# A change to a kernel

A Trainium2 kernel in raw Bass. Each change is traced through the code before it is run; then its result is given, and at the end why.

## The kernel

This version passes the check below. Parts that the changes do not touch are left out, as marked.

~~~python
from contextlib import ExitStack
import concourse.bass as bass
from concourse import mybir
import numpy as np
P = 128
ALU = mybir.AluOpType
ACT = mybir.ActivationFunctionType
AX = mybir.AxisListType
F32 = mybir.dt.float32
BF16 = mybir.dt.bfloat16
I32 = mybir.dt.int32
EPS = 1e-5
FAR = 1.0e30
SKIP = float(1 << 20)
CUTOFF = 5.0
# ... lines 16 to 23 stand in the diff
    SPECIES = table.shape[0]
    DC = D // P
    HD = 32
    HPC = P // HD
# ... lines 28 to 33 stand in the diff
    REST_P = REST // REST_J
    assert REST_P * REST_J == REST and REST_P % 16 == 0 and REST_P <= P and G % 2 == 0
    EB = 2 * P
    B = -(-E // EB)
    T = 2 * B
    FULL_T, REST_E = divmod(E, P)
    assert T == FULL_T + 1 and B % 2 == 1 and T <= P
    ctx = ExitStack()
    def sb(name, shape, dt=F32):
        return ctx.enter_context(nc.sbuf_tensor(name, shape, dt))
    def sem(name):
        return ctx.enter_context(nc.semaphore(name))
    def sems(name):
        return [sem(f"{name}{i}") for i in range(2)]
    ps = ctx.enter_context(nc.psum_tensor("ps", [P, 8, 512], F32))
    def bank(k):
        return ps[:, k, :].rearrange("p (c n) -> p c n", c=2)
    ident = sb("ident", [P, P])
    ones_mean = sb("ones_mean", [P, P])
# ... lines 53 to 58 stand in the diff
    wc_mean = sb("wc_mean", [P, 2 * DC])
    w_mix = sb("w_mix", [P, DC, D])
# ... lines 61 to 67 left out
    wd = sb("wd", [RBF + 1, D])
# ... lines 69 to 71 left out
    rows_i = sb("rows_i", [T, 3, P], I32)
    rows_f = sb("rows_f", [T, 4, P])
    cols = sb("cols", [P, 4, T])
# ... lines 75 to 100 stand in the diff
    same = sb("same", [P, 2, EB])
    neg = sb("neg", [P, 2, EB])
# ... lines 103 to 108 left out
    atT = sb("atT", [RBF + 1, EB])
    emb = sb("emb", [P, 2, EB])
# ... lines 111 to 117 stand in the diff
    ev = sb("ev", [P, 2, EB])
    den = sb("den", [P, 2, 2, EB])
    num = sb("num", [P, 2, 2, EB])
    agg = sb("agg", [P, 2, 2, EB])
    rd = sb("rd", [P, 2, 2, HPC])
    rdx = sb("rdx", [P, 2, 2, P])
# ... lines 124 to 137 stand in the diff
    s_pad = sem("pads_set")
    s_const = sem("constants_set")
# ... lines 140 to 150 left out
    s_echain = sem("edge_arithmetic")
    s_idx = sem("edge_indices_ready")
    s_hs = sem("constants_cleared")
    s_wsum = sem("weight_sums")
# ... lines 155 to 175 stand in the diff
    s_w1 = sem("node_weights_landed")
# ... lines 177 to 183 stand in the diff
    e_hot = sem("onehot_ready")
    e_same = sem("same_receiver_ready")
    e_neg = sem("restart_offset_ready")
# ... lines 187 to 197 left out
    e_atp = sem("attributes_transposed")
# ... lines 199 to 201 left out
    e_wdp = sem("filter_product")
    e_msg = sem("messages_ready")
# ... lines 204 to 210 stand in the diff
    e_ev = sem("weighted_values_ready")
    e_den = sem("denominator_ready")
    e_num = sem("numerator_ready")
    e_agg = sem("aggregate_ready")
    e_denp = sem("denominator_columns")
    e_rd = sem("reciprocal_ready")
# ... lines 217 to 220 left out
    e_z = sem("edge_z_ready")
    e_zp = sem("edge_z_transposed")
# ... lines 223 to 236 stand in the diff
    o_steps = out[0:(G - 1) * STEP, :].rearrange("(g p j) d -> g p (j d)", p=P, j=ROWS)
    x_rest = x[(G - 1) * STEP:N, :].rearrange("(p j) d -> p (j d)", j=REST_J)
    o_rest = out[(G - 1) * STEP:N, :].rearrange("(p j) d -> p (j d)", j=REST_J)
    attr_blocks = attr[0:(B - 1) * EB, :].rearrange("(b t p) r -> b p t r", t=2, p=P)
    ntype_rows = ntype.rearrange("(n a) -> n a", a=1)
    def cut_to(g_last, np_, nj):
        return (REST_P, REST_J) if g_last else (np_, nj)
    def own(eng, passed):
        eng.sem_inc(passed, 1)
    @block.sync
    def _(sp):
        with nc.allow_non_contiguous_dma(reason="bias columns, once"):
# ... lines 249 to 256 stand in the diff
                n = a.shape[0]
                full = n // P
                sp.dma_start(rows_i[0:full, k, :], a[0:full * P].rearrange("(t p) -> t p", p=P)).then_inc(s_rows, 16)
                sp.dma_start(rows_i[full:full + 1, k, 0:n - full * P],
                             a[full * P:n].rearrange("(t p) -> t p", t=1)).then_inc(s_rows, 16)
            sp.dma_start(rows_f[0:FULL_T, 3, :], weight[0:FULL_T * P].rearrange("(t p) -> t p", p=P)).then_inc(s_rows, 16)
            sp.dma_start(rows_f[FULL_T:FULL_T + 1, 3, 0:REST_E],
                         weight[FULL_T * P:E].rearrange("(t p) -> t p", t=1)).then_inc(s_rows, 16)
            sp.dma_start(w_raw[:, 0:3 * DC, :], w_qkv.rearrange("(c p) n -> p c n", p=P)).then_inc(s_w, 16)
            sp.dma_start(w_raw[:, 3 * DC:, :], w_ff.rearrange("(c p) n -> p c n", p=P)).then_inc(s_w, 16)
            sp.dma_start(bff_col[:], b_ff.rearrange("(c p) -> p c", p=P)).then_inc(s_w, 16)
            sp.dma_start(bqkv[:], b_qkv.rearrange("(c p) -> p c", p=P)).then_inc(s_w, 16)
# ... lines 269 to 295 stand in the diff
        load_attr(0, 0)
        load_attr(0, 1)
        with sp.Fori(1, (B - 1) // 2) as h:
            for par in range(2):
                load_attr(h, par)
        sp.wait_ge(e_atc, 3 * (B - 2))
        e0 = (B - 1) * EB
        sp.dma_start(at[:, 0, 0, :], attr[e0:e0 + P, :]).then_inc(e_at[0], 16)
        sp.dma_start(at[0:REST_E, 0, 1, :], attr[e0 + P:E, :]).then_inc(e_at[0], 16)
        for par in range(2):
            sp.wait_ge(n_out[par], 16 * (G // 2))
    @block.gpsimd
    def _(pool):
# ... lines 309 to 311 left out
        pool.memset(ident[:], 0.0).then_inc(s_pad, 1)
        pool.memset(neg_half[:], -0.5).then_inc(s_const, 1)
        pool.memset(ones_mean[:], 1.0 / D).then_inc(s_const, 1)
        pool.wait_ge(s_pad, 1)
# ... lines 316 to 374 stand in the diff
        def gathers(h, par):
            b = 2 * h + par
# ... lines 377 to 436 stand in the diff
            pool.tensor_copy(idx_b[:, 2, 2 * par:2 * par + 2], idx[:, b, 4:6]).then_inc(e_sci, 1)
        def scatter(h, par):
            b = 2 * h + par
            pool.wait_ge(e_sci, b + 1)
            pool.wait_ge(e_oe, 2 * (b + 1))
            own(pool, s_pool_passed)
            for t in range(2):
                pool.indirect_dma_start(out, bass.IndirectOffsetOnAxis(idx_b[:, 2, 2 * par + t:2 * par + t + 1], 0), oe[:, par, t, :], None,
# ... lines 445 to 472 stand in the diff
            pool.wait_ge(n_out[par], 16 * (G // 2))
        edge(0, 0, one=False, two=False)
        edge(0, 1, two=False)
        for par in range(2):
            edge(1, par)
        with pool.Fori(2, (B - 1) // 2) as h:
            for par in range(2):
                edge(h, par)
        L = (B - 1) // 2
        edge(L, 0, ahead=False)
        edge(L, 1, now=False, ahead=False)
        edge(L + 1, 0, now=False, ahead=False, one=False)
        pool.wait_ge(e_sc[0], 16 * 2 * (L + 1))
        pool.wait_ge(e_sc[1], 16 * 2 * L)
    @block.tensor
    def _(pe):
        mm = pe.matmul
# ... lines 490 to 503 left out
        def z_transposes(h, par, np_=P, nj=ROWS):
# ... lines 505 to 512 left out
        def z_product(h, par, np_=P, nj=ROWS):
# ... lines 514 to 528 left out
        def node(h, par, last=False):
            hn, pn = back(h, par, -1)
            if last:
                z_transposes(hn, pn, REST_P, REST_J)
            else:
                z_transposes(hn, pn)
            z_product(h, par)
        node(0, 1)
        for par in range(2):
# ... lines 538 to 543 left out
        def project(out_bank, weights, moving, done):
            for c in range(2):
                for k in range(DC):
                    last = mm(bank(out_bank)[:, c, :], wT[:, k, weights + c * P:weights + (c + 1) * P], moving[:, k, :],
                              start=k == 0, stop=k == DC - 1)
            last.then_inc(done, 1)
        def edge(h, par, now=True, one=True):
            b = 2 * h + par
            h1, p1 = back(h, par, 1)
# ... lines 553 to 566 stand in the diff
                        last = pe.transpose(bank(1)[:, c, t * P:(t + 1) * P], xs[:, par, t, c * P:(c + 1) * P], ident[:])
                last.then_inc(e_xsp, 1)
                after(pe, e_emb, b)
                for c in range(DC):
                    for t in range(2):
                        last = pe.transpose(bank(2)[:, c, t * P:(t + 1) * P], xd[:, par, t, c * P:(c + 1) * P], ident[:])
                last.then_inc(e_xdp, 1)
            if one:
                pe.wait_ge(e_den, 2 * (b1 + 1))
# ... lines 576 to 583 stand in the diff
                after(pe, e_t2, b - 1)
                project(3, 0, xdT[:, par], e_qp)
# ... lines 586 to 588 left out
            if one:
                pe.wait_ge(e_rdx, b1 + 1)
                pe.wait_ge(e_d, b1 + 1)
# ... lines 592 to 596 left out
            if now:
                after(pe, e_y, 2 * (b - 1))
                project(5, 2 * D, xsT, e_vp)
                pe.wait_ge(e_atc, 3 * (b + 1))
# ... lines 601 to 649 left out
        edge(0, 0, one=False)
        edge(0, 1)
        for par in range(2):
# ... lines 653 to 656 left out
        L = (B - 1) // 2
        edge(L, 0)
        edge(L, 1, now=False)
    @block.scalar
    def _(act):
        for k in range(DC):
            for r in range(2):
                act.wait_ge(s_wtp, 8 * k + 4 * r + 4)
                act.activation(wT[:, k, r * 512:(r + 1) * 512], ps[:, 4 + 2 * k + r, :], ACT.Copy).then_inc(s_wtc, 1)
        act.wait_ge(s_echain, 7)
        act.activation(ct[:, 3, :], ct[:, 2, :], ACT.Sin, bias=half_pi[:], scale=-float(np.pi) / CUTOFF).then_inc(s_sin, 1)
        def zT_copy(h, par):
            g = 2 * h + par
            for c in range(DC):
# ... lines 671 to 690 stand in the diff
            node(1, par)
# ... lines 692 to 700 stand in the diff
            h2, p2 = back(h, par, 2)
            b2 = 2 * h2 + p2
            if now:
                after(act, e_same, b - 1)
                after(act, e_dbc, 2 * b)
# ... lines 706 to 711 stand in the diff
                act.wait_ge(e_xdp, b + 1)
                after(act, e_z, 2 * (b - 1))
                act.activation(xdT[:, par].rearrange("p c n -> p (c n)"), ps[:, 2, :], ACT.Copy).then_inc(e_xdc, 1)
            if one:
                act.wait_ge(e_rd, b1 + 1)
                after(act, e_rdp, b1)
                act.activation(rdx[:].rearrange("p t c (h a) -> p (t c h) a", a=HD),
                               rd[:].rearrange("p t c (h a) -> p (t c h) a", a=1).to_broadcast([P, 4 * HPC, HD]), ACT.Copy).then_inc(e_rdx, 1)
            if now:
                act.wait_ge(e_qp, b + 1)
                after(act, e_prod, 2 * b)
                for c in range(2):
                    act.activation(qT[:, c, :], bank(3)[:, c, :], ACT.Identity, bias=bqkv[:, c:c + 1]).then_inc(e_q, 1)
                act.wait_ge(e_vp, b + 1)
                after(act, e_ev, b)
                for c in range(2):
# ... lines 728 to 738 stand in the diff
                act.activation(atT[:], ps[0:RBF + 1, 0, 0:EB], ACT.Copy).then_inc(e_atT, 1)
# ... lines 740 to 757 stand in the diff
            edge(1, par)
        with act.Fori(2, (B - 1) // 2) as h:
# ... lines 760 to 766 stand in the diff
    def _(dve):
        dve.memset(head_sum[:], 0.0).then_inc(s_hs, 1)
        dve.memset(half_pi[:], float(np.pi) / 2).then_inc(s_hs, 1)
# ... lines 770 to 776 stand in the diff
        dve.wait_ge(s_id, 1)
        for c in range(DC):
            dve.tensor_tensor(wc[:, c, c * P:(c + 1) * P], wc[:, c, c * P:(c + 1) * P], ident[:], ALU.add).then_inc(s_wchain, 1)
        dve.wait_ge(s_wchain, 2)
        dve.tensor_reduce(wc_mean[:], wc[:], AX.X, ALU.add).then_inc(s_wsum, 1)
        dve.tensor_reduce(bc_mean[:], bc[:], AX.X, ALU.add).then_inc(s_wsum, 1)
        dve.wait_ge(s_wsum, 2)
        dve.tensor_scalar(wc_mean[:], wc_mean[:], 1.0 / D, None, ALU.mult).then_inc(s_wsum, 1)
        dve.tensor_scalar(bc_mean[:], bc_mean[:], 1.0 / D, None, ALU.mult).then_inc(s_wsum, 1)
        dve.wait_ge(s_wsum, 4)
        for c in range(2 * DC):
            dve.tensor_scalar(wc[:, c, :], wc[:, c, :], wc_mean[:, c:c + 1], None, ALU.subtract).then_inc(s_wchain, 1)
        dve.tensor_scalar(bc[:], bc[:], bc_mean[:], None, ALU.subtract).then_inc(s_wchain, 1)
        dve.wait_ge(s_cm, 1)
        for c in range(DC):
            dve.tensor_tensor(w_mix[:, c, :], wc[:, c, :], ps[:, 0, 0:D], ALU.subtract).then_inc(s_wready, 1)
# ... lines 793 to 799 left out
        dve.tensor_scalar(ct_i[:], ct[:, 0, :], 0.5 / CUTOFF, None, ALU.mult).then_inc(s_echain, 1)
        dve.wait_ge(s_echain, 2)
        dve.tensor_copy(ct[:, 1, :], ct_i[:]).then_inc(s_echain, 1)
        dve.wait_ge(s_echain, 3)
        dve.scalar_tensor_tensor(out=ct[:, 2, :], in0=ct[:, 1, :], scalar=-2.0 * CUTOFF, in1=ct[:, 0, :], op0=ALU.mult, op1=ALU.add).then_inc(s_echain, 1)
        dve.wait_ge(s_echain, 4)
        dve.scalar_tensor_tensor(out=ct[:, 0, :], in0=ct[:, 2, :], scalar=-1.0, in1=ct[:, 2, :], op0=ALU.mult, op1=ALU.max).then_inc(s_echain, 1)
        dve.wait_ge(s_echain, 5)
        dve.tensor_scalar(ct[:, 1, :], ct[:, 0, :], -1.0, 2.0 * CUTOFF, ALU.mult, ALU.add).then_inc(s_echain, 1)
        dve.wait_ge(s_echain, 6)
        dve.tensor_tensor(ct[:, 2, :], ct[:, 0, :], ct[:, 1, :], ALU.min).then_inc(s_echain, 1)
        dve.wait_ge(s_sin, 1)
        dve.tensor_scalar(ct[:, 0, :], ct[:, 3, :], 0.5, 0.5, ALU.mult, ALU.add).then_inc(s_echain, 1)
        dve.tensor_tensor(ct[:, 1, :], cols[:, 1, :], cols[:, 2, :], ALU.is_equal).then_inc(s_echain, 1)
        dve.wait_ge(s_echain, 9)
        def pairs(a):
            return a.rearrange("p (b t) -> p b t", t=2)
# ... lines 817 to 825 stand in the diff
        dve.tensor_tensor(tab_res[:], tab[:], tab3[:, 0, :], ALU.subtract).then_inc(s_tab, 1)
        dve.wait_ge(s_tab, 2)
        dve.tensor_copy(tab3[:, 1, :], tab_res[:]).then_inc(s_tab, 1)
        dve.wait_ge(s_tab, 3)
        dve.tensor_tensor(tab[:], tab_res[:], tab3[:, 1, :], ALU.subtract).then_inc(s_tab, 1)
# ... lines 831 to 834 left out
        dve.tensor_copy(lane[:], lane_i[:]).then_inc(s_idx, 1)
        def stats(h, par, np_=P, nj=ROWS):
            g = 2 * h + par
            dve.wait_ge(n_z, g + 1)
            after(dve, n_mv, g - 1)
            for j in range(nj):
# ... lines 841 to 856 stand in the diff
                last = dve.scalar_tensor_tensor(out=yn[0:np_, par, j * D:(j + 1) * D],
                                                in0=ps[0:np_, 4 + 2 * par + j // 2, (j % 2) * D:(j % 2 + 1) * D],
                                                scalar=r1[0:np_, par, j:j + 1], in1=bc[0:np_, :], op0=ALU.mult, op1=ALU.add)
            last.then_inc(n_yy, 1)
        def final(h, par, np_=P, nj=ROWS):
            g = 2 * h + par
# ... lines 863 to 883 stand in the diff
        with dve.Fori(2, G // 2 - 1) as h:
# ... lines 885 to 892 stand in the diff
            h1, p1 = back(h, par, 1)
            b1 = 2 * h1 + p1
            if now:
                dve.wait_ge(e_bcp, b + 1)
                dve.wait_ge(e_dbc, 2 * (b + 1))
                after(dve, e_embp, b)
# ... lines 899 to 910 stand in the diff
                for c in range(2):
                    dve.wait_ge(e_q, 2 * b + c + 1)
                    dve.scalar_tensor_tensor(out=prod[:, c, :], in0=bank(4)[:, c, :], scalar=bqkv[:, 2 + c:3 + c], in1=qT[:, c, :],
                                             op0=ALU.add, op1=ALU.mult).then_inc(e_prod, 1)
            if one:
                dve.wait_ge(e_rdp, b1 + 1)
                dve.wait_ge(e_num, 2 * (b1 + 1))
                after(dve, e_ffp, b1)
                dve.tensor_tensor(oT[:], bank(6), num[:, p1], ALU.mult).then_inc(e_o, 1)
                dve.wait_ge(e_ffp, b1 + 1)
                after(dve, e_mixp, b1)
                for c in range(2):
                    dve.scalar_tensor_tensor(out=zeT[:, c, :], in0=bank(1)[:, c, :], scalar=bff_col[:, c:c + 1], in1=xdT[:, p1, c, :],
                                             op0=ALU.add, op1=ALU.add).then_inc(e_z, 1)
            if now:
# ... lines 926 to 931 left out
                for c in range(2):
                    dve.tensor_tensor_scan(out=mx[:, par, c, 1:EB + 1], data0=neg[:, par, :], data1=bank(6)[:, c, :],
                                           initial=mx[:, par, c, 0:1], op0=ALU.add, op1=ALU.max).then_inc(e_m, 1)
                dve.wait_ge(e_m, 2 * (b + 1))
                after(dve, e_ex, b)
                dve.tensor_tensor(dlt[:], bank(6), mx[:, par, :, 1:EB + 1], ALU.subtract).then_inc(e_d, 1)
                dve.wait_ge(e_wdp, b + 1)
                dve.wait_ge(e_emb, b + 1)
                dve.tensor_tensor(msg[:], bank(4), emb[:], ALU.mult).then_inc(e_msg, 1)
            if one:
                dve.wait_ge(e_zp, b1 + 1)
                for t in range(2):
                    last = dve.bn_stats(est[:, t, :], bank(0)[:, t, :])
                last.then_inc(e_st, 1)
                dve.wait_ge(e_st, b1 + 1)
# ... lines 947 to 957 stand in the diff
                for c in range(2):
                    after(dve, e_den, 2 * b)
                    dve.tensor_tensor_scan(out=den[:, par, c, :], data0=resc[:, c, :], data1=ex[:, c, :],
                                           initial=den[:, 1 - par, c, EB - 1:EB], op0=ALU.mult, op1=ALU.add).then_inc(e_den, 1)
                dve.wait_ge(e_ev, b + 1)
                after(dve, e_num, 2 * b)
                for c in range(2):
                    dve.tensor_tensor_scan(out=num[:, par, c, :], data0=resc[:, c, :], data1=ev[:, c, :],
                                           initial=num[:, 1 - par, c, EB - 1:EB], op0=ALU.mult, op1=ALU.add).then_inc(e_num, 1)
# ... lines 967 to 969 left out
                for c in range(2):
                    dve.tensor_tensor_scan(out=agg[:, par, c, :], data0=same[:, par, :], data1=msg[:, c, :],
# ... lines 972 to 982 stand in the diff
        for par in range(2):
            edge(1, par)
        with dve.Fori(2, (B - 1) // 2) as h:
            for par in range(2):
                edge(h, par)
        L = (B - 1) // 2
        edge(L, 0)
        edge(L, 1, now=False)
# ... lines 991 to 1008 left out
~~~

## The check

Each version is built for the chip and then run in the instruction-level simulator with its race detector on. The run must end, and the outputs must be finite and agree with the reference within bounds. A version can fail by a data race, a semaphore race, a deadlock, NaN or inf, wrong values, a read of memory that it has not written, or a refusal by the build. The simulator fills memory that was never written with NaN and refuses most reads of bytes that still belong to an earlier tile.

## Change 1, to the kernel above

~~~diff
--- before.py
+++ after.py
@@ -16,8 +16,8 @@
 def after(eng, sem, count):
     if not (isinstance(count, int) and count < 1):
         eng.wait_ge(sem, count)
-def back(h, par, k):
-    return h + (par - k) // 2, (par - k) % 2
+def back(h, par, k, unroll=2):
+    return h + (par - k) // unroll, (par - k) % unroll
 def build(nc, x, src, dst, attr, weight, ntype, w_qkv, b_qkv, w_ff, b_ff, table, w_dist, b_dist, w_comb, b_comb, out):
     N, D = x.shape
     E, RBF = attr.shape
@@ -28,6 +28,7 @@
     SCALE = float(1.0 / np.sqrt(HD))
     ROWS = 4
     STEP = P * ROWS
+    SLOTS = 4
     G = -(-N // STEP)
     REST = N - (G - 1) * STEP
     REST_J = 3
@@ -53,6 +54,7 @@
     head_sum = sb("head_sum", [P, P])
     lane = sb("lane", [P, 1])
     lane_i = sb("lane_i", [P, 1], I32)
+    eps_col = sb("eps_col", [P, 1])
     half_pi = sb("half_pi", [P, 1])
     neg_half = sb("neg_half", [P, ROWS])
     wc = sb("wc", [P, 2 * DC, D])
@@ -75,26 +77,27 @@
     ct = sb("ct", [P, 4, T])
     ct_i = sb("ct_i", [P, T], I32)
     idx = sb("idx", [P, B, 6], I32)
-    fcol = sb("fcol", [P, B, 4])
-    xin = sb("xin", [P, 2, ROWS * D])
+    src_i = sb("src_i", [P, T], I32)
+    fcol = sb("fcol", [P, B, 6])
+    ty_idx = sb("ty_idx", [P, SLOTS, 1], I32)
+    ty = sb("ty", [P, SLOTS, 1], I32)
+    xin = sb("xin", [P, SLOTS, ROWS * D])
     zin = sb("zin", [P, 2, ROWS * D])
     zT = sb("zT", [P, 2, DC, ROWS * P])
     stat = sb("stat", [P, 2, ROWS, 6])
     mv = sb("mv", [P, 2, ROWS, 2])
-    r1a = sb("r1a", [P, 2, ROWS])
+    sd1 = sb("sd1", [P, 2, ROWS])
     r1 = sb("r1", [P, 2, ROWS])
     yn = sb("yn", [P, 2, ROWS * D])
     junk = sb("junk", [P, ROWS, D])
     ss = sb("ss", [P, 2, ROWS])
-    r2a = sb("r2a", [P, 2, ROWS])
+    sd2 = sb("sd2", [P, 2, ROWS])
     r2 = sb("r2", [P, 2, ROWS])
     on = sb("on", [P, 2, ROWS * D])
     idx_b = sb("idx_b", [P, 3, 6], I32)
-    fcol_b = sb("fcol_b", [P, 2, 4])
+    fcol_b = sb("fcol_b", [P, 2, 6])
     xs = sb("xs", [P, 2, 2, D])
     xd = sb("xd", [P, 2, 2, D])
-    ty = sb("ty", [P, 2, 2], I32)
-    ty_f = sb("ty_f", [P, 2, 2])
     at = sb("at", [P, 2, 2, RBF])
     atc = sb("atc", [P, 2, RBF + 1])
     dbc = sb("dbc", [P, 2, EB + 1])
@@ -111,7 +114,7 @@
     msg = sb("msg", [P, 2, EB])
     mx = sb("mx", [P, 2, 2, EB + 1])
     dlt = sb("dlt", [P, 2, EB])
-    ua = sb("ua", [P, 2, EB])
+    raw = sb("raw", [P, 2, EB])
     ub = sb("ub", [P, 2, EB])
     resc = sb("resc", [P, 2, EB])
     ex = sb("ex", [P, 2, EB])
@@ -124,14 +127,11 @@
     oT = sb("oT", [P, 2, EB])
     zeT = sb("zeT", [P, 2, EB])
     est = sb("est", [P, 2, 6])
-    emv = sb("emv", [P, 2, 2])
-    er1a = sb("er1a", [P, 2])
-    er1 = sb("er1", [P, 2])
+    mom = sb("mom", [P, 4, 2])
+    er_a = sb("er_a", [P, 4])
+    er = sb("er", [P, 4])
     t2 = sb("t2", [P, 2, D])
     ye = sb("ye", [P, 2, 2, D])
-    ess = sb("ess", [P, 2])
-    er2a = sb("er2a", [P, 2])
-    er2 = sb("er2", [P, 2])
     oe = sb("oe", [P, 2, 2, D])
     s_w = sem("weights_landed")
     s_rows = sem("edge_rows_landed")
@@ -155,21 +155,25 @@
     s_tab = sem("table_parts")
     s_pool_passed = sem("pool_waits_passed")
     s_dve_passed = sem("vector_waits_passed")
-    n_x = sems("node_rows_landed")
+    n_x = [sem(f"node_rows_landed{i}") for i in range(SLOTS)]
     n_out = sems("node_rows_stored")
+    n_ty = [sem(f"type_landed{i}") for i in range(SLOTS)]
+    n_ti = sem("type_index_copied")
+    n_tf = sem("type_float")
     n_z = sem("node_z_ready")
     n_tp = sem("node_z_transposed")
     n_tc = sem("node_zT_copied")
     n_y = sem("node_product_ready")
     n_st = sem("node_stats")
     n_mv = sem("node_moments")
-    n_ra = sem("node_var_eps")
+    n_s1 = sem("node_std1")
     n_r1 = sem("node_rstd1")
     n_yy = sem("node_y_ready")
     n_ss = sem("node_squares_summed")
-    n_rb = sem("node_var2_eps")
+    n_s2 = sem("node_std2")
     n_r2 = sem("node_rstd2")
-    n_o = sem("node_output_ready")
+    n_oa = sem("node_output_scalar_half")
+    n_od = sem("node_output_vector_half")
     e_at = sems("attributes_landed")
     e_g = sems("gathers_landed")
     e_sc = sems("scatter_landed")
@@ -177,7 +181,6 @@
     e_sci = sem("scatter_indices_copied")
     e_idx = sem("block_indices_copied")
     e_fc = sem("block_columns_copied")
-    e_ty = sem("types_float")
     e_atc = sem("attributes_scaled")
     e_bcp = sem("receivers_types_broadcast")
     e_dbc = sem("receivers_copied")
@@ -204,7 +207,7 @@
     e_m0 = sem("maximum_carried")
     e_m = sem("running_maximum_ready")
     e_d = sem("score_minus_maximum")
-    e_ua = sem("maximum_before")
+    e_raw = sem("rescale_exponential")
     e_u = sem("maximum_drop")
     e_resc = sem("rescale_ready")
     e_ex = sem("exponential_ready")
@@ -223,14 +226,12 @@
     e_st = sem("edge_stats")
     e_mv = sem("edge_moments")
     e_ra = sem("edge_var_eps")
-    e_r1 = sem("edge_rstd1")
+    e_r = sem("edge_rstds")
     e_aggp = sem("aggregate_product")
     e_t2 = sem("aggregate_term_ready")
     e_mixp = sem("mix_product")
     e_y = sem("edge_y_ready")
     e_ss = sem("edge_squares_summed")
-    e_rb = sem("edge_var2_eps")
-    e_r2 = sem("edge_rstd2")
     e_oe = sem("edge_output_ready")
     block = ctx.enter_context(nc.Block())
     x_steps = x[0:(G - 1) * STEP, :].rearrange("(g p j) d -> g p (j d)", p=P, j=ROWS)
@@ -249,8 +250,8 @@
             sp.dma_start(wc[:], w_comb.rearrange("(c p) n -> p c n", p=P)).then_inc(s_w1, 16)
             sp.dma_start(bc[:], b_comb.rearrange("(a n) -> a n", a=1).to_broadcast([P, D])).then_inc(s_w1, 16)
             sp.dma_start(bff_row[:], b_ff.rearrange("(a n) -> a n", a=1).to_broadcast([P, D])).then_inc(s_w1, 16)
-            sp.dma_start(xin[:, 0, :], x_steps[0]).then_inc(n_x[0], 16)
-            sp.dma_start(xin[:, 1, :], x_steps[1]).then_inc(n_x[1], 16)
+            for g in range(SLOTS):
+                sp.dma_start(xin[:, g, :], x_steps[g]).then_inc(n_x[g], 16)
             sp.wait_ge(s_pad, 1)
             shifted = dst[1:E]
             for k, a in enumerate((src, dst, shifted)):
@@ -269,27 +270,36 @@
             sp.dma_start(wd[0:RBF, :], w_dist).then_inc(s_w, 16)
             sp.dma_start(wd[RBF:RBF + 1, :], b_dist.rearrange("(a n) -> a n", a=1)).then_inc(s_w, 16)
             sp.dma_start(tab[:], table).then_inc(s_w, 16)
-        def store(h, par, last=False):
-            sp.wait_ge(n_o, 2 * h + par + 1)
+        def load(h, q, last=False):
+            g = SLOTS * h + q
+            sp.wait_ge(n_z, g - SLOTS + 1)
             if last:
-                sp.dma_start(o_rest, on[0:REST_P, par, 0:REST_J * D]).then_inc(n_out[par], 16)
+                sp.dma_start(xin[0:REST_P, q, 0:REST_J * D], x_rest).then_inc(n_x[q], 16)
             else:
-                sp.dma_start(o_steps[2 * h + par], on[:, par, :]).then_inc(n_out[par], 16)
-        def load(h, par, last=False):
-            sp.wait_ge(n_z, 2 * h + par - 1)
+                sp.dma_start(xin[:, q, :], x_steps[g]).then_inc(n_x[q], 16)
+        def store(h, q, last=False):
+            g = SLOTS * h + q
+            sp.wait_ge(n_od, g + 1)
+            sp.wait_ge(n_oa, g + 1)
             if last:
-                sp.dma_start(xin[0:REST_P, par, 0:REST_J * D], x_rest).then_inc(n_x[par], 16)
+                sp.dma_start(o_rest, on[0:REST_P, q % 2, 0:REST_J * D]).then_inc(n_out[q % 2], 16)
             else:
-                sp.dma_start(xin[:, par, :], x_steps[2 * h + par]).then_inc(n_x[par], 16)
-        with sp.Fori(1, G // 2 - 1) as h:
-            for par in range(2):
-                load(h, par)
-                store(h - 1, par)
-        for par in range(2):
-            load(G // 2 - 1, par, last=par == 1)
-            store(G // 2 - 2, par)
-        for par in range(2):
-            store(G // 2 - 1, par, last=par == 1)
+                sp.dma_start(o_steps[g], on[:, q % 2, :]).then_inc(n_out[q % 2], 16)
+        H = G // SLOTS
+        store_at = lambda h, q, **kw: store(*back(h, q, 3, SLOTS), **kw)
+        store(0, 0)
+        for q in range(SLOTS):
+            load(1, q)
+            store_at(1, q)
+        with sp.Fori(2, H) as h:
+            for q in range(SLOTS):
+                load(h, q)
+                store_at(h, q)
+        for q in range(G % SLOTS):
+            load(H, q, last=SLOTS * H + q == G - 1)
+            store_at(H, q)
+        for g in range(G - 3, G):
+            store(g // SLOTS, g % SLOTS, last=g == G - 1)
         def load_attr(h, par):
             after(sp, e_atc, 3 * (2 * h + par - 1))
             sp.dma_start(at[:, par, :, :], attr_blocks[2 * h + par]).then_inc(e_at[par], 16)
@@ -316,59 +326,62 @@
         pool.affine_select(out=ident[:], in_=ident[:], compare_op=ALU.not_equal, fill=1.0, base=0,
                            pattern=[[-1, P]], channel_multiplier=1).then_inc(s_id, 1)
         pool.wait_ge(s_const, 4)
-        def z_add(h, par, np_=P, nj=ROWS):
-            g = 2 * h + par
-            pool.wait_ge(n_x[par], 16 * (h + 1))
+        def z_add(h, q, np_=P, nj=ROWS):
+            g = SLOTS * h + q
+            par = q % 2
+            pool.wait_ge(n_x[q], 16 * (h + 1))
             after(pool, n_tp, 2 * (g - 1))
             after(pool, n_st, g - 1)
             z = zin[0:np_, par, 0:nj * D].rearrange("p (j d) -> p j d", j=nj)
-            xx = xin[0:np_, par, 0:nj * D].rearrange("p (j d) -> p j d", j=nj)
+            xx = xin[0:np_, q, 0:nj * D].rearrange("p (j d) -> p j d", j=nj)
             bb = bff_row[0:np_, :].rearrange("p (a d) -> p a d", a=1).to_broadcast([np_, nj, D])
             pool.tensor_tensor(z, xx, bb, ALU.add).then_inc(n_z, 1)
-        def rstd1(h, par, np_=P, nj=ROWS):
-            g = 2 * h + par
-            pool.wait_ge(n_mv, g + 1)
-            after(pool, n_yy, g - 1)
+        def type_gather(h, q):
+            g = SLOTS * h + q
+            after(pool, n_ty[q], 16 * h)
             own(pool, s_pool_passed)
-            pool.tensor_scalar(r1a[0:np_, par, 0:nj], mv[0:np_, par, 0:nj, 1], 1.0, EPS, ALU.mult, ALU.add).then_inc(n_ra, 1)
-            pool.wait_ge(n_ra, g + 1)
-            pool.tensor_tensor(r1[0:np_, par, 0:nj], r1a[0:np_, par, 0:nj], neg_half[0:np_, 0:nj], ALU.pow).then_inc(n_r1, 1)
-        def rstd2(h, par, np_=P, nj=ROWS):
-            g = 2 * h + par
-            pool.wait_ge(n_ss, g + 1)
-            after(pool, n_o, g - 1)
+            pool.tensor_copy(ty_idx[:, q, :], src_i[:, g:g + 1] if isinstance(g, int) else src_i[:, bass.ds(g, 1)]).then_inc(n_ti, 1)
+            pool.wait_ge(n_ti, g + 1)
+            after(pool, n_tf, g - SLOTS + 1)
             own(pool, s_pool_passed)
-            pool.tensor_scalar(r2a[0:np_, par, 0:nj], ss[0:np_, par, 0:nj], 1.0, EPS, ALU.mult, ALU.add).then_inc(n_rb, 1)
-            pool.wait_ge(n_rb, g + 1)
-            pool.tensor_tensor(r2[0:np_, par, 0:nj], r2a[0:np_, par, 0:nj], neg_half[0:np_, 0:nj], ALU.pow).then_inc(n_r2, 1)
+            pool.indirect_dma_start(ty[:, q, :], None, ntype_rows, bass.IndirectOffsetOnAxis(ty_idx[:, q, :], 0)).then_inc(n_ty[q], 16)
+        def type_float(h, q):
+            g = SLOTS * h + q
+            pool.wait_ge(n_ty[q], 16 * (h + 1))
+            own(pool, s_pool_passed)
+            pool.tensor_copy(fcol[:, 2 * h + q // 2, 4 + q % 2:5 + q % 2], ty[:, q, :]).then_inc(n_tf, 1)
+        def node(h, q, last=False):
+            if last:
+                z_add(h, q, REST_P, REST_J)
+            else:
+                z_add(h, q)
+            type_float(*back(h, q, 2, SLOTS))
+            type_gather(h, q)
         pool.iota(lane_i[:], [[0, 1]], base=0, channel_multiplier=1).then_inc(s_lane, 1)
         pool.wait_ge(s_w1, 16 * 3)
         z_add(0, 0)
         z_add(0, 1)
-        rstd1(0, 0)
-        def node(h, par, last=False):
-            hn, pn = back(h, par, -1)
-            if last:
-                z_add(hn, pn, REST_P, REST_J)
-            else:
-                z_add(hn, pn)
-            rstd1(h, par)
-            hb, pb = back(h, par, 1)
-            rstd2(hb, pb)
-        node(0, 1)
-        for par in range(2):
-            node(1, par)
-        with pool.Fori(2, G // 2 - 1) as h:
-            for par in range(2):
-                node(h, par)
-        node(G // 2 - 1, 0, last=True)
-        rstd1(G // 2 - 1, 1, REST_P, REST_J)
-        rstd2(G // 2 - 1, 0)
-        rstd2(G // 2 - 1, 1, REST_P, REST_J)
+        pool.wait_ge(s_idx, 1)
+        type_gather(0, 0)
+        type_gather(0, 1)
+        H = G // SLOTS
+        for q in range(2, SLOTS):
+            node(0, q)
+        for q in range(SLOTS):
+            node(1, q)
+        with pool.Fori(2, H) as h:
+            for q in range(SLOTS):
+                node(h, q)
+        for q in range(G % SLOTS):
+            node(H, q, last=SLOTS * H + q == G - 1)
+        for g in range(G - 2, G):
+            type_float(g // SLOTS, g % SLOTS)
+        pool.wait_ge(n_tf, G)
         def indices(h, par):
             b = 2 * h + par
-            after(pool, e_g[par], 96 * h)
+            after(pool, e_g[par], 64 * h)
             after(pool, e_bcp, b - 1)
+            after(pool, e_atc, 3 * (b - 1))
             own(pool, s_pool_passed)
             pool.tensor_copy(idx_b[:, par, :], idx[:, b, :]).then_inc(e_idx, 1)
             pool.tensor_copy(fcol_b[:, par, :], fcol[:, b, :]).then_inc(e_fc, 1)
@@ -377,60 +390,32 @@
             pool.wait_ge(e_idx, b + 1)
             after(pool, e_xsp, b - 1)
             after(pool, e_xdp, b - 1)
-            after(pool, e_ty, b - 1)
             own(pool, s_pool_passed)
             for t in range(2):
                 pool.indirect_dma_start(xs[:, par, t, :], None, x, bass.IndirectOffsetOnAxis(idx_b[:, par, t:t + 1], 0)).then_inc(e_g[par], 16)
                 pool.indirect_dma_start(xd[:, par, t, :], None, x, bass.IndirectOffsetOnAxis(idx_b[:, par, 2 + t:3 + t], 0)).then_inc(e_g[par], 16)
-                pool.indirect_dma_start(ty[:, par, t:t + 1], None, ntype_rows,
-                                        bass.IndirectOffsetOnAxis(idx_b[:, par, t:t + 1], 0)).then_inc(e_g[par], 16)
-        def float_types(h, par):
-            b = 2 * h + par
-            pool.wait_ge(e_g[par], 96 * (h + 1))
-            after(pool, e_bcp, b - 1)
-            own(pool, s_pool_passed)
-            pool.tensor_copy(ty_f[:, par, :], ty[:, par, :]).then_inc(e_ty, 1)
-        def scale_attr(h, par, partial=False):
-            b = 2 * h + par
-            after(pool, e_atp, b)
-            pool.wait_ge(e_at[par], 16 * (h + (2 if partial else 1)))
-            pool.wait_ge(e_fc, b + 1)
-            own(pool, s_pool_passed)
-            for t in range(2):
-                pool.tensor_scalar(atc[:, t, 0:RBF], at[:, par, t, :], fcol_b[:, par, t:t + 1], None, ALU.mult).then_inc(e_atc, 1)
-            pool.tensor_copy(atc[:, :, RBF], fcol_b[:, par, 0:2]).then_inc(e_atc, 1)
         def drop(h, par):
             b = 2 * h + par
             pool.wait_ge(e_m, 2 * (b + 1))
             pool.wait_ge(e_m0, b + 1)
-            pool.wait_ge(e_neg, b + 1)
-            nb = neg[:, par, :].rearrange("p (a n) -> p a n", a=1).to_broadcast([P, 2, EB])
-            pool.tensor_tensor(ua[:], mx[:, par, :, 0:EB], nb, ALU.add).then_inc(e_ua, 1)
-            pool.wait_ge(e_ua, b + 1)
-            after(pool, e_resc, b)
-            pool.tensor_tensor(ub[:], ua[:], mx[:, par, :, 1:EB + 1], ALU.subtract).then_inc(e_u, 1)
+            after(pool, e_raw, b)
+            pool.tensor_tensor(ub[:], mx[:, par, :, 0:EB], mx[:, par, :, 1:EB + 1], ALU.subtract).then_inc(e_u, 1)
         def weigh(h, par):
             b = 2 * h + par
             pool.wait_ge(e_ex, b + 1)
             pool.wait_ge(e_v, 2 * (b + 1))
             after(pool, e_num, 2 * b)
             pool.tensor_tensor(ev[:], ex[:], vT[:], ALU.mult).then_inc(e_ev, 1)
-        def edge_rstd1(h, par):
+        def rstds(h, par):
             b = 2 * h + par
-            pool.wait_ge(e_mv, 2 * (b + 1))
-            after(pool, e_y, 2 * b)
+            after(pool, e_mv, 2 * b)
+            after(pool, e_ss, 2 * (b - 1))
+            after(pool, e_y, 2 * (b - 1))
+            after(pool, e_oe, 2 * (b - 2))
             own(pool, s_pool_passed)
-            pool.tensor_scalar(er1a[:], emv[:, :, 1], 1.0, EPS, ALU.mult, ALU.add).then_inc(e_ra, 1)
-            pool.wait_ge(e_ra, b + 1)
-            pool.tensor_tensor(er1[:], er1a[:], neg_half[:, 0:2], ALU.pow).then_inc(e_r1, 1)
-        def edge_rstd2(h, par):
-            b = 2 * h + par
-            pool.wait_ge(e_ss, 2 * (b + 1))
-            after(pool, e_oe, 2 * b)
-            own(pool, s_pool_passed)
-            pool.tensor_scalar(er2a[:], ess[:], 1.0, EPS, ALU.mult, ALU.add).then_inc(e_rb, 1)
-            pool.wait_ge(e_rb, b + 1)
-            pool.tensor_tensor(er2[:], er2a[:], neg_half[:, 0:2], ALU.pow).then_inc(e_r2, 1)
+            pool.tensor_scalar(er_a[:], mom[:, :, 1], 1.0, EPS, ALU.mult, ALU.add).then_inc(e_ra, 1)
+            pool.wait_ge(e_ra, b)
+            pool.tensor_tensor(er[:], er_a[:], neg_half[:], ALU.pow).then_inc(e_r, 1)
         def scatter_indices(h, par):
             b = 2 * h + par
             own(pool, s_pool_passed)
@@ -445,28 +430,22 @@
                                         bounds_check=N - 1, oob_is_err=False).then_inc(e_sc[par], 16)
         def edge(h, par, now=True, ahead=True, one=True, two=True):
             hn, pn = back(h, par, -1)
-            h1, p1 = back(h, par, 1)
             h2, p2 = back(h, par, 2)
-            if now:
-                float_types(h, par)
-                scale_attr(h, par, partial=not ahead)
             if ahead:
                 indices(hn, pn)
+                gathers(hn, pn)
+            if now:
+                drop(h, par)
+            if one or two:
+                rstds(h, par)
             if two:
-                edge_rstd2(h2, p2)
                 after(pool, e_sc[p2], 16 * 2 * h2)
+                own(pool, s_pool_passed)
                 scatter_indices(h2, p2)
-            if ahead:
-                gathers(hn, pn)
+            if now:
+                weigh(h, par)
             if two:
                 scatter(h2, p2)
-            if now:
-                drop(h, par)
-            if one:
-                edge_rstd1(h1, p1)
-            if now:
-                weigh(h, par)
-        pool.wait_ge(s_idx, 1)
         indices(0, 0)
         gathers(0, 0)
         for par in range(2):
@@ -553,14 +532,13 @@
             b1 = 2 * h1 + p1
             if now:
                 pe.wait_ge(e_fc, b + 1)
-                pe.wait_ge(e_ty, b + 1)
                 after(pe, e_st, b - 1)
                 for t in range(2):
                     pe.transpose(ps[:, 0, t * P:(t + 1) * P], fcol_b[:, par, 2 + t:3 + t].to_broadcast([P, P]), ident[:])
                 for t in range(2):
-                    last = pe.transpose(ps[:, 0, EB + t * P:EB + (t + 1) * P], ty_f[:, par, t:t + 1].to_broadcast([P, P]), ident[:])
+                    last = pe.transpose(ps[:, 0, EB + t * P:EB + (t + 1) * P], fcol_b[:, par, 4 + t:5 + t].to_broadcast([P, P]), ident[:])
                 last.then_inc(e_bcp, 1)
-                pe.wait_ge(e_g[par], 96 * (h + 1))
+                pe.wait_ge(e_g[par], 64 * (h + 1))
                 after(pe, e_z, 2 * (b - 1))
                 for c in range(DC):
                     for t in range(2):
@@ -576,8 +554,8 @@
                 after(pe, e_rd, b1)
                 for t in range(2):
                     for c in range(DC):
-                        o = (2 * t + c) * HPC
-                        last = mm(ps[:, 7, o:o + HPC], den[:, p1, c, t * P:(t + 1) * P], ident[:, 0:P:HD], start=True, stop=True)
+                        o = (2 * t + c) * P
+                        last = pe.transpose(ps[:, 7, o:o + P], den[:, p1, c, t * P:(t + 1) * P], ident[:])
                 last.then_inc(e_denp, 1)
             if now:
                 pe.wait_ge(e_xdc, b + 1)
@@ -671,20 +649,43 @@
                 act.wait_ge(n_tp, 2 * g + c + 1)
                 after(act, n_y, 2 * (g - 1))
                 act.activation(zT[:, par, c, :], ps[:, 2 * par + c, :], ACT.Copy).then_inc(n_tc, 1)
+        def std1(h, par, np_=P, nj=ROWS):
+            g = 2 * h + par
+            act.wait_ge(n_mv, g + 1)
+            after(act, n_r1, g - 1)
+            act.activation(sd1[0:np_, par, 0:nj], mv[0:np_, par, 0:nj, 1], ACT.Sqrt, bias=eps_col[0:np_, :]).then_inc(n_s1, 1)
         def squares(h, par, np_=P, nj=ROWS):
             g = 2 * h + par
             act.wait_ge(n_yy, g + 1)
-            after(act, n_rb, g - 1)
-            after(act, n_ss, g)
+            after(act, n_s2, g)
             for j in range(nj):
                 last = act.activation(junk[0:np_, j, :], yn[0:np_, par, j * D:(j + 1) * D], ACT.Square,
                                       scale=float(D ** -0.5), accum_out=ss[0:np_, par, j:j + 1])
             last.then_inc(n_ss, 1)
+            act.wait_ge(n_ss, g + 1)
+            after(act, n_r2, g - 1)
+            act.activation(sd2[0:np_, par, 0:nj], ss[0:np_, par, 0:nj], ACT.Sqrt, bias=eps_col[0:np_, :]).then_inc(n_s2, 1)
+        def final(h, par, np_=P):
+            g = 2 * h + par
+            act.wait_ge(n_r2, g + 1)
+            after(act, n_out[par], 16 * h)
+            for j in range(2):
+                last = act.activation(on[0:np_, par, j * D:(j + 1) * D], yn[0:np_, par, j * D:(j + 1) * D], ACT.Copy,
+                                      scale=r2[0:np_, par, j:j + 1])
+            last.then_inc(n_oa, 1)
         zT_copy(0, 0)
+        std1(0, 0)
         zT_copy(0, 1)
+        std1(0, 1)
         squares(0, 0)
-        def node(h, par):
-            zT_copy(*back(h, par, -1))
+        def node(h, par, last=False):
+            hn, pn = back(h, par, -1)
+            zT_copy(hn, pn)
+            if last:
+                std1(hn, pn, REST_P, REST_J)
+            else:
+                std1(hn, pn)
+            final(*back(h, par, 1))
             squares(h, par)
         node(0, 1)
         for par in range(2):
@@ -692,9 +693,11 @@
         with act.Fori(2, G // 2 - 1) as h:
             for par in range(2):
                 node(h, par)
-        node(G // 2 - 1, 0)
+        node(G // 2 - 1, 0, last=True)
+        final(G // 2 - 1, 0)
         squares(G // 2 - 1, 1, REST_P, REST_J)
-        def edge(h, par, now=True, one=True, two=True):
+        final(G // 2 - 1, 1, REST_P)
+        def edge(h, par, now=True, one=True, two=True, partial=False):
             b = 2 * h + par
             h1, p1 = back(h, par, 1)
             b1 = 2 * h1 + p1
@@ -706,6 +709,12 @@
                 act.activation(dbc[:, par, 0:1], dbc[:, 1 - par, EB:EB + 1], ACT.Copy).then_inc(e_dbc, 1)
                 act.wait_ge(e_bcp, b + 1)
                 act.activation(dbc[:, par, 1:EB + 1], ps[:, 0, 0:EB], ACT.Copy).then_inc(e_dbc, 1)
+                act.wait_ge(e_at[par], 16 * (h + (2 if partial else 1)))
+                act.wait_ge(e_fc, b + 1)
+                after(act, e_atp, b)
+                for t in range(2):
+                    act.activation(atc[:, t, 0:RBF], at[:, par, t, :], ACT.Copy, scale=fcol_b[:, par, t:t + 1]).then_inc(e_atc, 1)
+                act.activation(atc[:, :, RBF], fcol_b[:, par, 0:2], ACT.Copy).then_inc(e_atc, 1)
                 act.wait_ge(e_xsp, b + 1)
                 after(act, e_vp, b)
                 act.activation(xsT[:].rearrange("p c n -> p (c n)"), ps[:, 1, :], ACT.Copy).then_inc(e_xsc, 1)
@@ -728,11 +737,10 @@
                     act.activation(vT[:, c, :], bank(5)[:, c, :], ACT.Identity, bias=bqkv[:, 4 + c:5 + c]).then_inc(e_v, 1)
             if two:
                 act.wait_ge(e_y, 2 * (b2 + 1))
-                after(act, e_rb, b2)
+                after(act, e_ra, b2 + 1)
                 after(act, e_ss, 2 * b2)
-                act.wait_ge(n_ss, G)
-                for t in range(2):
-                    act.activation(junk[:, t, :], ye[:, p2, t, :], ACT.Square, scale=float(D ** -0.5), accum_out=ess[:, t:t + 1]).then_inc(e_ss, 1)
+                for t in range(2):
+                    act.activation(junk[:, t, :], ye[:, p2, t, :], ACT.Square, scale=float(D ** -0.5), accum_out=mom[:, 2 + t, 1:2]).then_inc(e_ss, 1)
             if now:
                 act.wait_ge(e_atp, b + 1)
                 after(act, e_wdp, b)
@@ -740,18 +748,18 @@
                 act.wait_ge(e_embp, b + 1)
                 after(act, e_msg, b)
                 act.activation(emb[:].rearrange("p c n -> p (c n)"), ps[:, 2, :], ACT.Copy).then_inc(e_emb, 1)
-            if two:
-                act.wait_ge(e_r2, b2 + 1)
-                after(act, e_sc[p2], 32 * h2)
-                for t in range(2):
-                    act.activation(oe[:, p2, t, :], ye[:, p2, t, :], ACT.Copy, scale=er2[:, t:t + 1]).then_inc(e_oe, 1)
             if now:
                 act.wait_ge(e_u, b + 1)
-                after(act, e_num, 2 * b)
-                act.activation(resc[:], ub[:], ACT.Exp, scale=SCALE).then_inc(e_resc, 1)
+                after(act, e_resc, b)
+                act.activation(raw[:], ub[:], ACT.Exp, scale=SCALE).then_inc(e_raw, 1)
                 act.wait_ge(e_d, b + 1)
                 after(act, e_ev, b)
                 act.activation(ex[:], dlt[:], ACT.Exp, scale=SCALE).then_inc(e_ex, 1)
+            if two:
+                act.wait_ge(e_r, b2 + 2)
+                after(act, e_sc[p2], 32 * h2)
+                for t in range(2):
+                    act.activation(oe[:, p2, t, :], ye[:, p2, t, :], ACT.Copy, scale=er[:, 2 + t:3 + t]).then_inc(e_oe, 1)
         edge(0, 0, one=False, two=False)
         edge(0, 1, two=False)
         for par in range(2):
@@ -760,7 +768,7 @@
             for par in range(2):
                 edge(h, par)
         L = (B - 1) // 2
-        edge(L, 0)
+        edge(L, 0, partial=True)
         edge(L, 1, now=False)
         edge(L + 1, 0, now=False, one=False)
     @block.vector
@@ -770,7 +778,9 @@
         for a in (mx, den, num, agg):
             dve.memset(a[:, 1], 0.0).then_inc(s_hs, 1)
         dve.memset(dbc[:, 1, EB:EB + 1], -5.0).then_inc(s_hs, 1)
-        dve.wait_ge(s_hs, 7)
+        dve.memset(eps_col[:], EPS).then_inc(s_hs, 1)
+        dve.memset(mom[:], 1.0).then_inc(s_hs, 1)
+        dve.wait_ge(s_hs, 9)
         for q in range(HPC):
             dve.memset(head_sum[q * HD:(q + 1) * HD, q * HD:(q + 1) * HD], 1.0).then_inc(s_hs, 1)
         dve.wait_ge(s_w1, 16 * 3)
@@ -817,9 +827,10 @@
         dve.scalar_tensor_tensor(out=fcol[:, :, 0:2], in0=pairs(cols[:, 3, :]), scalar=CUTOFF, in1=pairs(ct[:, 0, :]), op0=ALU.is_lt, op1=ALU.mult).then_inc(s_echain, 1)
         dve.scalar_tensor_tensor(out=idx[:, :, 4:6], in0=pairs(ct[:, 1, :]), scalar=SKIP, in1=pairs(cols[:, 1, :]), op0=ALU.mult, op1=ALU.add).then_inc(s_echain, 1)
         dve.tensor_copy(fcol[:, :, 2:4], pairs(cols[:, 1, :])).then_inc(s_echain, 1)
+        dve.tensor_scalar(src_i[:], cols[:, 0, :], 0.0, None, ALU.max).then_inc(s_echain, 1)
         for k in range(2):
             dve.tensor_scalar(idx[:, :, 2 * k:2 * k + 2], pairs(cols[:, k, :]), 0.0, None, ALU.max).then_inc(s_echain, 1)
-        dve.wait_ge(s_echain, 14)
+        dve.wait_ge(s_echain, 15)
         dve.wait_ge(s_w, 16 * 7)
         dve.tensor_copy(tab3[:, 0, :], tab[:]).then_inc(s_tab, 1)
         dve.wait_ge(s_tab, 1)
@@ -841,16 +852,28 @@
                 last = dve.bn_stats(stat[0:np_, par, j, :], zin[0:np_, par, j * D:(j + 1) * D])
             last.then_inc(n_st, 1)
             dve.wait_ge(n_st, g + 1)
-            after(dve, n_ra, g - 1)
+            after(dve, n_s1, g - 1)
             own(dve, s_dve_passed)
             for j in range(nj):
                 last = dve.bn_aggr(mv[0:np_, par, j, :], stat[0:np_, par, j, :])
             last.then_inc(n_mv, 1)
+        def rstd1(h, par, np_=P, nj=ROWS):
+            g = 2 * h + par
+            dve.wait_ge(n_s1, g + 1)
+            after(dve, n_yy, g - 1)
+            dve.reciprocal(r1[0:np_, par, 0:nj], sd1[0:np_, par, 0:nj]).then_inc(n_r1, 1)
+        def rstd2(h, par, np_=P, nj=ROWS):
+            g = 2 * h + par
+            dve.wait_ge(n_s2, g + 1)
+            after(dve, n_od, g - 1)
+            after(dve, n_oa, g - 1)
+            dve.reciprocal(r2[0:np_, par, 0:nj], sd2[0:np_, par, 0:nj]).then_inc(n_r2, 1)
         def y(h, par, np_=P, nj=ROWS):
             g = 2 * h + par
             dve.wait_ge(n_r1, g + 1)
             after(dve, n_ss, g - 1)
-            after(dve, n_o, g - 1)
+            after(dve, n_od, g - 1)
+            after(dve, n_oa, g - 1)
             for j in range(nj):
                 if j % 2 == 0:
                     dve.wait_ge(n_y, 2 * g + j // 2 + 1)
@@ -863,21 +886,24 @@
             dve.wait_ge(n_r2, g + 1)
             dve.wait_ge(n_yy, g + 1)
             after(dve, n_out[par], 16 * h)
-            for j in range(nj):
+            for j in range(2, nj):
                 last = dve.tensor_scalar(on[0:np_, par, j * D:(j + 1) * D], yn[0:np_, par, j * D:(j + 1) * D],
                                          r2[0:np_, par, j:j + 1], None, ALU.mult)
-            last.then_inc(n_o, 1)
+            last.then_inc(n_od, 1)
         stats(0, 0)
+        rstd1(0, 0)
         stats(0, 1)
         y(0, 0)
         def node(h, par, last=False):
+            rstd1(h, par)
+            rstd2(*back(h, par, 1))
             hn, pn = back(h, par, -1)
             if last:
                 stats(hn, pn, REST_P, REST_J)
             else:
                 stats(hn, pn)
+            final(*back(h, par, 1))
             y(h, par)
-            final(*back(h, par, 1))
         node(0, 1)
         for par in range(2):
             node(1, par)
@@ -885,8 +911,11 @@
             for par in range(2):
                 node(h, par)
         node(G // 2 - 1, 0, last=True)
+        rstd1(G // 2 - 1, 1, REST_P, REST_J)
+        rstd2(G // 2 - 1, 0)
+        final(G // 2 - 1, 0)
         y(G // 2 - 1, 1, REST_P, REST_J)
-        final(G // 2 - 1, 0)
+        rstd2(G // 2 - 1, 1, REST_P, REST_J)
         final(G // 2 - 1, 1, REST_P, REST_J)
         def edge(h, par, now=True, one=True):
             b = 2 * h + par
@@ -899,12 +928,11 @@
                 dve.tensor_scalar(hot[0:SPECIES, :], ps[0:SPECIES, 0, EB:2 * EB], lane[0:SPECIES, 0:1], None, ALU.is_equal).then_inc(e_hot, 1)
                 dve.tensor_tensor(same[:, par, :], dbc[:, par, 1:EB + 1], dbc[:, par, 0:EB], ALU.is_equal).then_inc(e_same, 1)
                 dve.wait_ge(e_same, b + 1)
-                after(dve, e_ua, b - 1)
                 dve.tensor_scalar(neg[:, par, :], same[:, par, :], -1.0, FAR, ALU.add, ALU.mult).then_inc(e_neg, 1)
             if one:
                 dve.wait_ge(e_denp, b1 + 1)
                 after(dve, e_rdx, b1)
-                dve.reciprocal(rd[:].rearrange("p t c h -> p (t c h)"), ps[:, 7, 0:4 * HPC]).then_inc(e_rd, 1)
+                dve.reciprocal(rd[:].rearrange("p t c h -> p (t c h)"), ps[:, 7, :].rearrange("p (a f) -> p a f", f=HD)[:, :, 0]).then_inc(e_rd, 1)
             if now:
                 dve.wait_ge(e_kp, b + 1)
                 after(dve, e_attp, b)
@@ -947,11 +975,16 @@
                 after(dve, e_ra, b1)
                 own(dve, s_dve_passed)
                 for t in range(2):
-                    dve.bn_aggr(emv[:, t, :], est[:, t, :]).then_inc(e_mv, 1)
+                    dve.bn_aggr(mom[:, t, :], est[:, t, :]).then_inc(e_mv, 1)
                 dve.wait_ge(e_aggp, b1 + 1)
                 after(dve, e_y, 2 * b1)
                 dve.tensor_tensor(t2[:], bank(3), bc[:].rearrange("p (a d) -> p a d", a=1).to_broadcast([P, 2, D]), ALU.add).then_inc(e_t2, 1)
             if now:
+                dve.wait_ge(e_raw, b + 1)
+                after(dve, e_num, 2 * b)
+                dve.scalar_tensor_tensor(out=resc[:], in0=raw[:], scalar=1.0,
+                                         in1=same[:, par, :].rearrange("p (a n) -> p a n", a=1).to_broadcast([P, 2, EB]),
+                                         op0=ALU.min, op1=ALU.mult).then_inc(e_resc, 1)
                 dve.wait_ge(e_resc, b + 1)
                 dve.wait_ge(e_ex, b + 1)
                 after(dve, e_denp, b - 1)
@@ -972,11 +1005,11 @@
                                            initial=agg[:, 1 - par, c, EB - 1:EB], op0=ALU.mult, op1=ALU.add).then_inc(e_agg, 1)
             if one:
                 dve.wait_ge(e_mixp, b1 + 1)
-                dve.wait_ge(e_r1, b1 + 1)
+                dve.wait_ge(e_r, b1 + 1)
                 dve.wait_ge(e_t2, b1 + 1)
                 after(dve, e_oe, 2 * (b1 - 1))
                 for t in range(2):
-                    dve.scalar_tensor_tensor(out=ye[:, p1, t, :], in0=bank(5)[:, t, :], scalar=er1[:, t:t + 1], in1=t2[:, t, :],
+                    dve.scalar_tensor_tensor(out=ye[:, p1, t, :], in0=bank(5)[:, t, :], scalar=er[:, t:t + 1], in1=t2[:, t, :],
                                              op0=ALU.mult, op1=ALU.add).then_inc(e_y, 1)
         edge(0, 0, one=False)
         edge(0, 1)
~~~

### Trace

1. Hunks in order.
- `back` gains `unroll`; `SLOTS = 4`; `eps_col` is added.
- `src_i`, `ty_idx`, `ty` are new, `fcol`/`fcol_b` widen to 6, and `xin` gets 4 slots. `sd1`/`sd2` replace `r1a`/`r2a`.
- `raw` replaces `ua`. `mom`, `er_a`, `er` (width 4) replace `emv`, `er1a`, `er1`, `ess`, `er2a`, `er2`.
- Semaphores: `n_x` x4, `n_ty`, `n_ti`, `n_tf`, `n_s1`, `n_s2`, `n_oa`, `n_od`, `e_raw`, `e_r`.
- Sync: four-slot loads, stores three steps behind.
- Pool: type gathers move to the node phase; attribute scaling and node rstds leave; `rstds` merges the edge ones; `drop` loses the `neg` term.
- PE: `den` is transposed whole into bank 7; types come from `fcol_b`; `e_g` counts 64.
- ACT: `std1`, a half of `final`, attribute scaling, `raw`, `mom` accumulation, a later `oe`.
- DVE: two memsets, `src_i`, reciprocals, the other half of `final`, `resc`, `mom`.

2. Setup counts. `s_hs`: `head_sum`, `half_pi`, four slices and `dbc` make 7, and `eps_col` and `mom` make 9, matching `dve.wait_ge(s_hs, 9)`. Any other waits on `s_hs` would stand in left-out lines. `s_echain` gains one increment for `src_i`, and the wait goes from 14 to 15. Both balance.

3. Does the four-slot load overwrite rows still being read? `load(1,0)` has g=4 and waits `n_z` >= 1, so `z_add` of step 0 has read slot 0. A middle g=9 waits `n_z` >= 6, that is steps 0 to 5, and slot 1 held step 5. No overwrite.

4. Can sync stall on `store(0,0)` ahead of `load(1,0)`? Step 0's store needs `final(0,0)`, done in DVE and ACT `node(0,1)`, which first needs `stats(1,0)`, the third step. Slot 2 was preloaded. In general store(g-3) needs the stats of step g-1, and load(g-1) was issued before it. Closed by `for g in range(SLOTS)`.

5. Node chain, g=0: `std1` waits `n_mv` 1 and `rstd1` waits `n_s1` 1. ACT `node(0,1)` issues `zT_copy(1,0)`, `std1(1,0)`, then `final(0,0)` on `n_r2` 1. DVE issues `rstd1(0,1)`, then `rstd2(0,0)` on `n_s2` 1, met by ACT `squares(0,0)` after DVE `y(0,0)`. No cycle. `r2` slot reuse: `rstd2` of g waits `n_od` and `n_oa` >= g-1, so step g-2 has been read. The two halves of `on` cover columns 0-1 and 2 up, and the store waits on both. With REST_J = 3, DVE still writes one column group.

6. Types. `type_gather` g waits `n_tf` >= g-3, so the earlier tenant of its `ty` slot was converted. `type_float` runs at lag 2, the last two after the loop, and `pool.wait_ge(n_tf, G)` precedes `indices`. It fills columns 0..G-1 of a table with T columns. Does G equal T? The printed lines do not assert it; T is 2 mod 4 because B is odd, and the tail code also needs G to be 2 mod 4. Shapes are not given, so this stays an unsettled side risk.

7. Edge indices and attributes. `fcol_b` is overwritten in `indices` after `e_bcp` b-1 and `e_atc` 3*(b-1), so PE and ACT have read block b-2. ACT is the new writer of `atc`, three increments per block, as the sync engine's `3 * (B - 2)` expects. The partial last block waits 16*(h+2), matching its two loads.

8. Bank 7. The four transposes write 128 columns each, 512 fp32, one 2 KiB bank, which the Trainium skill's PSUM page gives as the limit. DVE reads column 0 of each group of 32, 16 values in (t, c, h) order, the same count as `rd`. PE waits `e_rd` b1 before rewriting. Other users of bank 7 are not all printed.

9. Rescale. `ub` is mx-before minus mx-after; a restart can make it positive, and `op0=ALU.min` with 1.0 then `same` limits it. `raw` is reused after `e_resc` b, and `ub` after `e_raw` b. `neg` lost its pool reader along with that reader's wait; the remaining `neg` reader is the DVE scan. Nothing breaks here.

10. `rstds`, first trips. Pool `edge(0,0)` has both flags false and skips it. `edge(0,1,two=False)` has b=1: it waits `e_mv` >= 2, which DVE `edge(0,1)` raises for block 0. `e_ra` and `e_r` become 1. DVE y waits `e_r` >= b1+1 = 1. Rows 2-3 of `mom` hold the memset 1.0, so no unwritten read. At b=2 it waits `e_mv` 4, `e_ss` 2, `e_y` 2; ACT squares block 0 after `e_ra` 1, and `oe` waits `e_r` >= b2+2 = 2. No crossed order: `drop` precedes `rstds`, and DVE posts `e_mv` before it waits for `e_raw`.

11. `rstds`, middle b: `e_mv` 2b covers block b-1, `e_ss` 2(b-1) covers block b-2. `er` reuse is covered by `e_y` 2(b-1) and `e_oe` 2(b-2). Consistent.

12. `rstds`, last trips. L=(B-1)//2, so `edge(L, 0, ahead=False)` has b=B-1 and `edge(L, 1, now=False, ahead=False)` has b=B, waiting `e_mv` >= 2B. Then `edge(L + 1, 0, now=False, ahead=False, one=False)` has b=2(L+1)=B+1. The guard `if one or two:` is true through `two`, so `rstds(L+1, 0)` runs and issues `after(pool, e_mv, 2 * b)`, a wait for 2B+2. The count is a plain integer above zero, so `after` emits it.

13. Who supplies 2B+2? The printed increments are `dve.bn_aggr(mom[:, t, :], est[:, t, :]).then_inc(e_mv, 1)`, two per DVE edge with `one`. `edge(0, 0, one=False)` gives none; b=1..B-1 and `edge(L, 1, now=False)` at b=B give B trips. The total is 2B. With B=3 as an illustration: trips b=1,2,3 give 6, and the pool wants 8 at b=4. The other waits there are met: `e_ss` 2B, `e_y` 2B, `e_oe` 2(B-1). The old code ran its moment wait only under `one`, with at most 2B. Lines after DVE's last printed edge are left out.

14. Consequence: Pool stops before `e_r` B+1. ACT's `edge(L + 1, 0, now=False, one=False)` has b2=B-1 and waits `act.wait_ge(e_r, b2 + 2)` = B+1, which only that `rstds` can raise. `oe` of the last block is never written, its scatter is never issued, and the run cannot end.

15. Weighing: the wait for 2B+2 against 2B increments fails on every schedule. The G-against-T question depends on unseen shapes and ranks below it; no race or illegal operand was found ahead of it. The forecast is a hang in the drain of the edge pipeline, with Pool waiting on `e_mv` and ACT on `e_r`.

Verdict before the run: it deadlocks (chance of passing: 4 in 100).

### Result

The version deadlocked.

~~~text
DeadlockException: Deadlock detected!
simulate(): machine quiescent with 5 timeline(s) still parked — deadlock:
  The program has branches, so an instruction said to be still to come may never run.
  Core 0: PL is stuck at I-972 (EventSemaphore, just before kernel.py:416): edge_moments (Sem201) is 98 and must be >= 100. Everything found on this core that adds to it has run; DVE I-3360 (BNStatsAggregate, kernel.py:978) is the last in program order.
  Core 0: SP is stuck at I-3382 (EventSemaphore): barrier_Pool_Activation_PE_DVE_SP_release (Sem97) is 0 and must be >= 1. PL I-3385 (EventSemaphore) would add 4, but comes 16 instructions after I-972, where PL is stuck.
  Core 0: ACT is stuck at I-2446 (EventSemaphore, just before kernel.py:762): edge_rstds (Sem203) is 49 and must be >= 50. PL I-976 (TensorTensor, kernel.py:418) would add 1, but comes 3 instructions after I-972, where PL is stuck.
  Core 0: PE is stuck at I-3378 (EventSemaphore, just after kernel.py:625): barrier_Pool_Activation_PE_DVE_SP_release (Sem97) is 0 and must be >= 1. PL I-3385 (EventSemaphore) would add 4, but comes 16 instructions after I-972, where PL is stuck.
  Core 0: DVE is stuck at I-3380 (EventSemaphore, just after kernel.py:1012): barrier_Pool_Activation_PE_DVE_SP_release (Sem97) is 0 and must be >= 1. PL I-3385 (EventSemaphore) would add 4, but comes 16 instructions after I-972, where PL is stuck.
~~~

## Trying a fix

Steps 12 to 14 found this. With B = 49, Pool's `edge_moments` 98 against 100 is 2B against 2B+2; ACT's `edge_rstds` 49 against 50 follows. The last `rstds` needs no new moments, so that wait must be issued only under `one`; its calculation must remain.

~~~diff
--- before.py
+++ after.py
@@ -407,7 +407,8 @@
             after(pool, e_num, 2 * b)
             pool.tensor_tensor(ev[:], ex[:], vT[:], ALU.mult).then_inc(e_ev, 1)
-        def rstds(h, par):
+        def rstds(h, par, one):
             b = 2 * h + par
-            after(pool, e_mv, 2 * b)
+            if one:
+                after(pool, e_mv, 2 * b)
             after(pool, e_ss, 2 * (b - 1))
             after(pool, e_y, 2 * (b - 1))
@@ -438,5 +439,5 @@
                 drop(h, par)
             if one or two:
-                rstds(h, par)
+                rstds(h, par, one)
             if two:
                 after(pool, e_sc[p2], 16 * 2 * h2)
~~~

The previous Pool trip already waited for all 98 moment increments, so rereading `mom` rows 0 and 1 is ordered. The final trip still waits for `e_ss` 98, `e_y` 98 and `e_oe` 96, all supplied, then raises `e_r` to 50. The last `oe` and scatter can follow. No space or count is added. The remaining risk is a wrong value or an unseen race which the hang hid. Chance of passing: 88 in 100.

The patched version passed the check.

The run confirms that with the moment wait under `one` the drain ends and the outputs agree; the patched version was not run on a chip. The patch cures the fault: the last `rstds` still computes, still waits for squares, and keeps its order behind the earlier moment wait in Pool's own sequence. It gives up no overlap and no part of the change.

## Why change 1 failed

The rule is the code's own arithmetic: a wait for at least a count can pass only if its producers reach that count. Before the change, the guards `one` and `two` kept each stage's wait on trips that had such a block; `if one or two:` removed that protection. The Trainium skill's page on debugging hangs lists unsatisfiable semaphore waits as a cause of hangs, so a chip would hang too (not run).

The trace in hindsight. Steps 12 to 14 decided it, and their general counts hold. Step 13's example is false: "trips b=1,2,3 give 6". With B=3 the printed DVE calls outside the `Fori` would be `edge(1, par)` for both values and then `edge(L, 0)` and `edge(L, 1, now=False)` with L = 1 again, with `edge(0, 1)` five `one` calls, not three; the peeled code does not fit B=3.

Steps 2, 8 and 13 rested partly on left-out lines; the message confirms the total of 2B in 13. Step 6's doubt about G and T is benign in the checked case: the patched version keeps those lines and passes. Step 1 calls `ty` new, but the earlier version already had a `ty`, of shape `[P, 2, 2]`, which the diff reshapes; nothing rests on it. No second fault showed.

To carry over. When two pipeline stages are merged into one helper that runs if either stage is live, evaluate each wait in the fill and drain calls where only one of them is live, and compare it with the total its producer can ever reach.
